# A change to a kernel

A Trainium2 kernel in Tile for eight cores. Each change is traced through the code before it is run; then its result is given, and at the end why.

## The inputs

From the reference program:

~~~python
kernel_name = 'mk_decoder_preln_d1_seqx_r8_1c11e7'
~~~

The reference program's inputs, by name, type and shape, before any split over the cores:

~~~text
x: bfloat16 [16, 256, 128]
ctx_1024: bfloat16 [16, 1601, 128]
L0_attn_Wqkv: bfloat16 [8, 24]
L0_attn_bqkv: bfloat16 [24]
L0_attn_Wr: bfloat16 [128, 128]
L0_attn_br: bfloat16 [128]
L0_xattn_W: bfloat16 [128, 128]
L0_xattn_b: bfloat16 [128]
L0_ffn_gate_w: bfloat16 [8, 128]
L0_ffn_gate_bias: bfloat16 [8]
L0_ffn_w1: bfloat16 [8, 256, 128]
L0_ffn_w2: bfloat16 [8, 128, 256]
L0_ffn_w3: bfloat16 [8, 256, 128]
L0_ffn_sw1: bfloat16 [256, 128]
L0_ffn_sw2: bfloat16 [128, 256]
L0_ffn_sw3: bfloat16 [256, 128]
~~~

## The kernel

This version passes the check below.

~~~python
import concourse.bass as bass
import concourse.tile as tile
from concourse import mybir
F32 = mybir.dt.float32
BF16 = mybir.dt.bfloat16
ALU = mybir.AluOpType
ACTF = mybir.ActivationFunctionType
AX = mybir.AxisListType
NB = 2
T = 512
M = 1601
NC_ = 13
LAST = 65
E = 8
EPS = 1e-5
def input_shard_spec():
    sh = (("core_a", "core_b", "hbm"), None, None)
    return {"x": sh, "ctx_1024": sh}
def dram(ap, offset, dims):
    return bass.AP(ap, offset, dims)
def kernel(tc, ins, outs):
    nc = tc.nc
    x, ctx = ins["x"], ins["ctx_1024"]
    Wqkv, bqkv, Wr, br = (ins["L0_attn_" + k] for k in ("Wqkv", "bqkv", "Wr", "br"))
    Wx, bx = ins["L0_xattn_W"], ins["L0_xattn_b"]
    gw, gb, w1, w2, w3, sw1, sw2, sw3 = (
        ins["L0_ffn_" + k] for k in ("gate_w", "gate_bias", "w1", "w2", "w3", "sw1", "sw2", "sw3"))
    out = outs[0]
    import contextlib
    with contextlib.ExitStack() as es:
        es.enter_context(tc.block(name="main", schedule_with_timeline_sim=True))
        cp = es.enter_context(tc.tile_pool(name="const", bufs=1))
        wk = es.enter_context(tc.tile_pool(name="work", bufs=2))
        p1 = es.enter_context(contextlib.ExitStack())
        ps_sc = p1.enter_context(tc.tile_pool(name="ps_sc", bufs=2, space=bass.MemoryType.PSUM))
        ps_t = p1.enter_context(tc.tile_pool(name="ps_t", bufs=2, space=bass.MemoryType.PSUM))
        ps_a = p1.enter_context(tc.tile_pool(name="ps_a", bufs=2, space=bass.MemoryType.PSUM))
        pools = {"sc": ps_sc, "t": ps_t, "a": ps_a}
        def sb(shape, dt, name):
            return cp.tile(shape, dt, name=name, tag=name)
        x_sb = sb([128, 4, 128], BF16, "x_sb")
        xv = x.rearrange("b (q p) d -> p (b q) d", p=128)
        nc.sync.dma_start(out=x_sb[:, 0:2, :], in_=xv[:, 0:2, :])
        wrep = sb([128, 24], BF16, "wrep")
        nc.scalar.dma_start(out=wrep[:], in_=dram(Wqkv, 0, [[0, 16], [24, 8], [1, 24]]))
        bq = sb([128, 2], BF16, "bq")
        nc.sync.dma_start(out=bq[:, 1:2], in_=dram(bqkv, 8, [[0, 16], [1, 8], [1, 1]]))
        nc.scalar.dma_start(out=bq[:, 0:1], in_=dram(bqkv, 0, [[0, 16], [1, 8], [1, 1]]))
        bv = sb([128, 8], BF16, "bv")
        nc.scalar.dma_start(out=bv[:], in_=dram(bqkv, 16, [[0, 128], [1, 8]]))
        nc.sync.dma_start(out=x_sb[:, 2:4, :], in_=xv[:, 2:4, :])
        wr = sb([128, 128], BF16, "wr")
        nc.sync.dma_start(out=wr[:], in_=Wr[:, :])
        brr = sb([128, 128], BF16, "brr")
        nc.vector.memset(brr[:], 0.0)
        nc.sync.dma_start(out=brr[0:1, :], in_=dram(br, 0, [[128, 1], [1, 128]]))
        bxc = sb([128, 1], BF16, "bxc")
        nc.sync.dma_start(out=bxc[:], in_=dram(bx, 0, [[1, 128], [1, 1]]))
        wxT = sb([128, 128], BF16, "wxT")
        nc.sync.dma_start_transpose(out=wxT[:], in_=Wx[:, :])
        gws = sb([8, 128], BF16, "gws")
        nc.sync.dma_start(out=gws[:], in_=gw[:, :])
        gbb = sb([128, 8], BF16, "gbb")
        nc.sync.dma_start(out=gbb[:], in_=dram(gb, 0, [[0, 128], [1, 8]]))
        ctx1 = [sb([128, NC_, 132], BF16, f"ctx1_{b}") for b in range(NB)]
        ctxT = [sb([128, NC_ * 128], BF16, f"ctxT{b}") for b in range(NB)]
        for b in range(NB):
            c = ctx1[b]
            nc.sync.dma_start_transpose(out=ctxT[b][:, 0:1600], in_=ctx[b, 0:1600, :])
            nc.sync.dma_start(out=ctxT[b][:, 1600:1601], in_=dram(ctx, (b * M + 1600) * 128, [[1, 128], [1, 1]]))
            nc.sync.dma_start(out=c[:, 0:12, 0:128],
                              in_=dram(ctx, b * M * 128, [[128, 128], [128 * 128, 12], [1, 128]]))
            nc.sync.dma_start(out=c[0:LAST, 12, 0:128],
                              in_=dram(ctx, (b * M + 1536) * 128, [[128, LAST], [1, 128]]))
        w1T = sb([128, 9, 256], BF16, "w1T")
        w3T = sb([128, 9, 256], BF16, "w3T")
        w2T = sb([128, 2, 9, 128], BF16, "w2T")
        for (dst, src, ssrc) in ((w1T, w1, sw1), (w3T, w3, sw3)):
            nc.sync.dma_start_transpose(out=dst[:, 0, :], in_=ssrc[:, :])
            nc.sync.dma_start_transpose(out=dst[:, 1:9, :].rearrange("p e i -> p (e i)"),
                                        in_=src.rearrange("e i d -> (e i) d"))
        for h in range(2):
            nc.sync.dma_start_transpose(out=w2T[:, h, 0, :], in_=sw2[:, h * 128:(h + 1) * 128])
            nc.sync.dma_start_transpose(out=w2T[:, h, 1:9, :].rearrange("p e d -> p (e d)"),
                                        in_=w2.rearrange("e d i -> (e d) i")[:, h * 128:(h + 1) * 128])
        wu = sb([128, 512], BF16, "wu")
        mhalf = sb([128, 4], F32, "mhalf")
        ident = sb([128, 128], BF16, "ident")
        hm = sb([128, 16], F32, "hm")
        bd = sb([128, 3, 16, 8], BF16, "bd")
        rm = sb([128, 4], F32, "rm")
        bqf = sb([128, 2], F32, "bqf")
        bxf = sb([128, 1], F32, "bxf")
        triu = sb([128, 128], BF16, "triu")
        tril = sb([128, 128], BF16, "tril")
        ones = sb([128, 128], BF16, "ones")
        v1 = sb([128, 4, 16, 9], BF16, "v1")
        perm = sb([128, 2, 2, 128], BF16, "perm")
        def const_first():
            nc.gpsimd.memset(mhalf[:], -0.5)
            nc.gpsimd.memset(hm[:], 1.0)
            nc.gpsimd.affine_select(out=hm[:], in_=hm[:], pattern=[[-8, 16]], compare_op=ALU.is_ge,
                                    fill=0.0, base=0, channel_multiplier=1)
            nc.gpsimd.affine_select(out=hm[:], in_=hm[:], pattern=[[8, 16]], compare_op=ALU.is_ge,
                                    fill=0.0, base=7, channel_multiplier=-1)
            nc.gpsimd.memset(ident[:], 1.0)
            nc.gpsimd.affine_select(out=ident[:], in_=ident[:], pattern=[[-1, 128]], compare_op=ALU.is_equal,
                                    fill=0.0, base=0, channel_multiplier=1)
            nc.gpsimd.memset(tril[:], 1.0)
            nc.gpsimd.affine_select(out=tril[:], in_=tril[:], pattern=[[1, 128]], compare_op=ALU.is_gt,
                                    fill=0.0, base=0, channel_multiplier=-1)
            nc.gpsimd.memset(v1[:, :, :, 8:9], 1.0)
        def const_more():
            nc.gpsimd.memset(ones[:], 1.0)
            nc.gpsimd.memset(triu[:], 1.0)
            nc.gpsimd.affine_select(out=triu[:], in_=triu[:], pattern=[[-1, 128]], compare_op=ALU.is_ge,
                                    fill=0.0, base=0, channel_multiplier=1)
        def const_last():
            for b in range(NB):
                nc.gpsimd.memset(ctx1[b][:, :, 128:129], 1.0)
                nc.gpsimd.memset(ctxT[b][:, M:], 0.0)
            nc.gpsimd.memset(perm[:], 1.0)
            nc.gpsimd.affine_select(out=perm[:], in_=perm[:], pattern=[[-1, 2], [128, 2], [-2, 128]], compare_op=ALU.is_equal,
                                    fill=0.0, base=0, channel_multiplier=1)
        vcopy = nc.vector.tensor_copy
        scopy = nc.scalar.copy
        def bd_build(q):
            nc.vector.tensor_tensor(out=bd[:, q],
                                    in0=wrep[:, q * 8:(q + 1) * 8].unsqueeze(1).to_broadcast([128, 16, 8]),
                                    in1=hm[:].unsqueeze(2).to_broadcast([128, 16, 8]), op=ALU.mult)
        def pst(shape, dt):
            return pools["t"].tile(shape, dt, name="pst", tag="pst")
        def psc():
            return pools["sc"].tile([128, 1024], F32, name="sc", tag="sc")
        def pacc(shape):
            return pools["a"].tile(shape, F32, name="pacc", tag="pacc")
        def ln_stats(xin, n, nm):
            st = wk.tile([128, n, 6], F32, name="st" + nm)
            mv = wk.tile([128, n, 2], F32, name="mv" + nm)
            rs = wk.tile([128, n, 1], F32, name="rs" + nm)
            for i in range(n):
                nc.vector.bn_stats(out=st[:, i, :], in_=xin[:, i, :])
            for i in range(n):
                nc.vector.bn_aggr(out=mv[:, i, :], in_=st[:, i, :])
            nc.vector.tensor_scalar(out=rs[:], in0=mv[:, :, 1:2], scalar1=EPS, scalar2=None, op0=ALU.add)
            nc.gpsimd.tensor_tensor(out=rs[:, :, 0], in0=rs[:, :, 0], in1=mhalf[:, 0:n], op=ALU.pow)
            return mv, rs
        def ln_apply(xin, xout, n, mv, rs):
            for i in range(n):
                nc.vector.tensor_scalar(out=xout[:, i, :], in0=xin[:, i, :], scalar1=mv[:, i, 0:1], scalar2=rs[:, i, :],
                                        op0=ALU.subtract, op1=ALU.mult)
        def layernorm(xin, xout, n, nm):
            ln_apply(xin, xout, n, *ln_stats(xin, n, nm))
        def transposes(dst, srcs, eng, pool):
            p = pool([128, 1024], BF16)
            w = 0
            for s in srcs:
                k = s.shape[0]
                nc.tensor.transpose(out=p[:, w:w + k], in_=s, identity=ident[0:k, 0:k])
                w += k
            eng(out=dst[:, 0:w], in_=p[:, 0:w])
        xn1 = sb([128, 4, 128], BF16, "xn1")
        xn1T = sb([128, T], BF16, "xn1T")
        qT = sb([128, T], BF16, "qT")
        kT = sb([128, T], BF16, "kT")
        kTm = sb([128, 4, T], BF16, "kTm")
        x1 = sb([128, 4, 128], F32, "x1")
        x2 = sb([128, 4, 128], F32, "x2")
        xn2T = sb([128, T], BF16, "xn2T")
        xn3T = sb([128, T], BF16, "xn3T")
        gwT = sb([128, 8], BF16, "gwT")
        def colsl(b):
            return slice(b * 256, b * 256 + 256)
        def sa_proj(b):
            cols = colsl(b)
            transposes(xn1T[:, cols], [xn1[:, 2 * b + i, :] for i in range(2)], vcopy, pst)
            p = pst([128, 512], F32)
            nc.tensor.matmul(p[:, 256:512], lhsT=bd[:, 1].rearrange("p h e -> p (h e)"), rhs=xn1T[:, cols],
                             start=True, stop=True, skip_group_check=True)
            nc.tensor.matmul(p[:, 0:256], lhsT=bd[:, 0].rearrange("p h e -> p (h e)"), rhs=xn1T[:, cols],
                             start=False, stop=True, skip_group_check=True)
            nc.vector.tensor_scalar(out=kT[:, cols], in0=p[:, 256:512], scalar1=bqf[:, 1:2], scalar2=None, op0=ALU.add)
            nc.scalar.activation(out=qT[:, cols], in_=p[:, 0:256], func=ACTF.Identity, bias=bqf[:, 0:1])
        def sa_mask(b, i):
            cols = colsl(b)
            nc.vector.tensor_scalar(out=kTm[:, i, cols], in0=kT[:, cols], scalar1=rm[:, i:i + 1], scalar2=None, op0=ALU.mult)
        def sa_v(b):
            pv = pst([128, 2, 128], F32)
            for i in range(2):
                t = 2 * b + i
                nc.tensor.matmul(pv[:, i, :], lhsT=xn1T[:, t * 128:(t + 1) * 128], rhs=bd[:, 2].rearrange("p h e -> p (h e)"),
                                 start=(i == 0), stop=True, skip_group_check=True)
            nc.vector.tensor_tensor(out=v1[:, 2 * b:2 * b + 2, :, 0:8], in0=pv[:].rearrange("p t (h e) -> p t h e", e=8),
                                    in1=bv[:].unsqueeze(1).unsqueeze(1).to_broadcast([128, 2, 16, 8]), op=ALU.add)
        po_sa = {}
        po_ca = {}
        def v_of(t):
            return v1[:, t].rearrange("p h e -> p (h e)")
        def sa_units(t):
            if t % 2:
                return [(t, a, c) for c in range(2) for a in range(2)]
            return [(t, a, None) for a in range(2)]
        def sa_heads(unit):
            t, a, c = unit
            b = t // 2
            for m in range(4):
                for n in range(2):
                    if c is None:
                        yield n * 512 + m * 128, m, 2 * a + n, 2 * b
                    else:
                        yield n * 512 + m * 128, 2 * c + m // 2, 2 * a + n, 2 * b + m % 2
        mask_turn = [0]
        def sa_S(unit):
            t, a, c = unit
            s = psc()
            for col, i, j, kb in sa_heads(unit):
                r = slice(32 * j, 32 * j + 32)
                nc.tensor.matmul(s[:, col:col + 128], lhsT=kTm[r, i, kb * 128:(kb + 1) * 128],
                                 rhs=qT[r, t * 128:(t + 1) * 128], start=(col % 512 == 0), stop=True, skip_group_check=True)
            pe = wk.tile([128, 1024], BF16, name="pexp", tag="pexp", bufs=4)
            nc.scalar.activation(out=pe[:], in_=s[:], func=ACTF.Exp, scale=float(8 ** -0.5))
            dg = pe[:].rearrange("p (m q) -> p m q", q=128)
            w = 8
            if c is not None:
                dg = dg[:, 1::2, :]
                w = 4
            if mask_turn[0] % 2 == 0:
                nc.vector.tensor_tensor(out=dg, in0=dg, in1=tril[:].unsqueeze(1).to_broadcast([128, w, 128]), op=ALU.mult)
            else:
                nc.gpsimd.affine_select(out=dg, in_=dg, pattern=[[0, w], [1, 128]],
                                        compare_op=ALU.is_gt, fill=0.0, base=0, channel_multiplier=-1)
            mask_turn[0] += 1
            return pe
        def sa_PV(unit, pe):
            t, a, c = unit
            b = t // 2
            if t not in po_sa:
                po_sa[t] = pacc([128, 512])
                po = po_sa[t]
                nc.tensor.matmul(po[:, 0:144], lhsT=triu[:], rhs=v_of(t), start=True, stop=False, skip_group_check=True)
                if t % 2 == 0:
                    nc.tensor.matmul(po[:, 0:144], lhsT=ones[:], rhs=v_of(t + 1), start=False, stop=False, skip_group_check=True)
            po = po_sa[t]
            for col, i, j, kb in sa_heads(unit):
                h = 4 * j + i
                hs = slice(9 * h, 9 * h + 9)
                nc.tensor.matmul(po[:, hs], lhsT=pe[:, col:col + 128], rhs=v_of(kb)[:, hs], start=False, stop=True,
                                 skip_group_check=True)
            nc.tensor.matmul(po[:, 256:512], lhsT=wu[:, 0:128], rhs=wu[:, 0:256], start=False, stop=True, skip_group_check=True)
        q2 = {}
        def chain_sa(t):
            tc_ = slice(t * 128, (t + 1) * 128)
            po3 = po_sa[t][:, 0:144].rearrange("p (h e) -> p h e", e=9)
            ri = wk.tile([128, 16, 1], F32, name="ri")
            nc.vector.reciprocal(out=ri[:], in_=po3[:, :, 8:9])
            on = wk.tile([128, 16, 8], BF16, name="on")
            nc.vector.tensor_tensor(out=on[:], in0=po3[:, :, 0:8], in1=ri[:].to_broadcast([128, 16, 8]), op=ALU.mult)
            oT = wk.tile([128, 128], BF16, name="oT")
            transposes(oT[:], [on[:].rearrange("p h e -> p (h e)")], vcopy, pst)
            x1p = pst([128, 1, 128], F32)
            nc.tensor.matmul(x1p[:, 0, :], lhsT=ident[:], rhs=x_sb[:, t, :], start=True, stop=False, skip_group_check=True)
            nc.tensor.matmul(x1p[:, 0, :], lhsT=ones[:], rhs=brr[:], start=False, stop=False, skip_group_check=True)
            nc.tensor.matmul(x1p[:, 0, :], lhsT=oT[:], rhs=wr[:], start=False, stop=True, skip_group_check=True)
            st = ln_stats(x1p, 1, "b")
            vcopy(out=x1[:, t, :], in_=x1p[:, 0, :])
            xn = wk.tile([128, 1, 128], BF16, name="xn2")
            ln_apply(x1[:, t:t + 1, :], xn[:], 1, *st)
            transposes(xn2T[:, tc_], [xn[:, 0, :]], vcopy, pst)
            p = pst([128, 128], F32)
            nc.tensor.matmul(p[:], lhsT=wxT[:], rhs=xn2T[:, tc_], start=True, stop=True)
            q2[t] = wk.tile([128, 128], BF16, name="q2", bufs=4)
            nc.vector.tensor_scalar(out=q2[t][:], in0=p[:], scalar1=bxf[:], scalar2=None, op0=ALU.add)
        def ca_units(t):
            return [(t, 0, 8), (t, 8, NC_)]
        def ca_S(unit):
            t, lo, hi = unit
            b = t // 2
            s = psc()
            for n, c in enumerate(range(lo, hi)):
                nc.tensor.matmul(s[:, n * 128:(n + 1) * 128], lhsT=ctxT[b][:, c * 128:(c + 1) * 128], rhs=q2[t][:],
                                 start=(n % 4 == 0), stop=True, skip_group_check=True)
            w = (hi - lo) * 128
            pe = wk.tile([128, 1024], BF16, name="pexp", tag="pexp", bufs=4)
            nc.scalar.activation(out=pe[:, 0:w], in_=s[:, 0:w], func=ACTF.Exp)
            return pe
        def ca_PV(unit, pe):
            t, lo, hi = unit
            b = t // 2
            if t not in po_ca:
                po_ca[t] = pacc([128, 132])
            po = po_ca[t]
            for n, c in enumerate(range(lo, hi)):
                k = 128 if c < 12 else LAST
                nc.tensor.matmul(po[:, 0:129], lhsT=pe[0:k, n * 128:(n + 1) * 128], rhs=ctx1[b][0:k, c, 0:129],
                                 start=(c == 0), stop=(c == NC_ - 1), skip_group_check=True)
        def chain_ca(t):
            po = po_ca[t]
            ri = wk.tile([128, 1], F32, name="ri2")
            nc.vector.reciprocal(out=ri[:], in_=po[:, 128:129])
            nc.vector.scalar_tensor_tensor(out=x2[:, t, :], in0=po[:, 0:128], scalar=ri[:],
                                           in1=x1[:, t, :], op0=ALU.mult, op1=ALU.add)
            xn = wk.tile([128, 1, 128], BF16, name="xn3")
            layernorm(x2[:, t:t + 1, :], xn[:], 1, "c")
            transposes(xn3T[:, t * 128:(t + 1) * 128], [xn[:, 0, :]], vcopy, pst)
        cb = sb([128, 4, 8], BF16, "cb")
        xe_t = [None, None]
        def gate(t, use_exp):
            pl = pst([128, 8], F32)
            nc.tensor.matmul(pl[:], lhsT=xn3T[:, t * 128:(t + 1) * 128], rhs=gwT[:], start=True, stop=True)
            S8 = [128, 8]
            mx = wk.tile([128, 1], F32, name="mx")
            ex = wk.tile(S8, F32, name="ex")
            sm = wk.tile([128, 1], F32, name="sm")
            if use_exp:
                nc.vector.tensor_reduce(out=mx[:], in_=pl[:], axis=AX.X, op=ALU.max, negate=True)
                nc.scalar.activation(out=ex[:], in_=pl[:], func=ACTF.Exp, bias=mx[:], accum_out=sm[:])
            else:
                nc.vector.tensor_reduce(out=mx[:], in_=pl[:], axis=AX.X, op=ALU.max)
                lg = wk.tile(S8, F32, name="lg")
                nc.vector.tensor_scalar(out=lg[:], in0=pl[:], scalar1=mx[:], scalar2=None, op0=ALU.subtract)
                th = wk.tile(S8, F32, name="th")
                nc.scalar.activation(out=th[:], in_=lg[:], func=ACTF.Tanh, scale=0.5)
                dn = wk.tile(S8, F32, name="dn")
                nc.vector.tensor_scalar(out=dn[:], in0=th[:], scalar1=-1.0, scalar2=1.0, op0=ALU.mult, op1=ALU.add)
                nc.vector.reciprocal(out=dn[:], in_=dn[:])
                nc.vector.scalar_tensor_tensor(out=ex[:], in0=th[:], scalar=1.0, in1=dn[:], op0=ALU.add, op1=ALU.mult)
                nc.vector.tensor_reduce(out=sm[:], in_=ex[:], axis=AX.X, op=ALU.add)
            bi = wk.tile(S8, F32, name="bi")
            nc.vector.scalar_tensor_tensor(out=bi[:], in0=gbb[:], scalar=sm[:], in1=ex[:], op0=ALU.mult, op1=ALU.add)
            rsm = wk.tile([128, 1], F32, name="rsm")
            nc.vector.reciprocal(out=rsm[:], in_=sm[:])
            m8 = wk.tile(S8, F32, name="m8")
            nc.vector.max(out=m8[:], in_=bi[:])
            scr = wk.tile(S8, F32, name="scr")
            nc.vector.tensor_scalar(out=scr[:], in0=ex[:], scalar1=rsm[:], scalar2=None, op0=ALU.mult)
            nc.vector.scalar_tensor_tensor(out=cb[:, t, :], in0=bi[:], scalar=m8[:, 1:2], in1=scr[:], op0=ALU.is_ge, op1=ALU.mult)
        def expand(b):
            cols = colsl(b)
            cbs = wk.tile([128, 8, 256], BF16, name="cbs")
            xe_t[b] = wk.tile([128, 8, 256], BF16, name="xe")
            for half in range(2):
                s = psc()
                for n in range(4):
                    e = 4 * half + n
                    for i in range(2):
                        nc.tensor.matmul(s[:, n * 256 + i * 128:n * 256 + (i + 1) * 128],
                                         lhsT=cb[:, 2 * b + i, e:e + 1].to_broadcast([128, 128]), rhs=ident[:],
                                         start=(n % 2 == 0 and i == 0), stop=True, skip_group_check=True)
                dst = cbs[:, 4 * half:4 * half + 4, :].rearrange("p e q -> p (e q)")
                (scopy if half == 0 else vcopy)(out=dst, in_=s[:])
                for n in range(0, 4, 2):
                    e = 4 * half + n
                    (nc.vector if half == 0 else nc.gpsimd).tensor_tensor(
                        out=xe_t[b][:, e:e + 2, :], in0=cbs[:, e:e + 2, :],
                        in1=xn3T[:, cols].unsqueeze(1).to_broadcast([128, 2, 256]), op=ALU.mult)
        yp = [None, None]
        hts = {}
        def ffn_h(b, e):
            cols = colsl(b)
            if (9 * b + e) % 3 == 2:
                g1, g3 = pst([128, 512], F32)[:], pst([128, 512], F32)[:]
            else:
                s = psc()
                g1, g3 = s[:, 0:512], s[:, 512:1024]
            xe = xn3T[:, cols] if e == 0 else xe_t[b][:, e - 1, :]
            for h in range(2):
                nc.tensor.matmul(g1[:, h * 256:(h + 1) * 256], lhsT=w1T[:, e, h * 128:(h + 1) * 128], rhs=xn3T[:, cols],
                                 start=(h == 0), stop=True, skip_group_check=True)
            for h in range(2):
                nc.tensor.matmul(g3[:, h * 256:(h + 1) * 256], lhsT=w3T[:, e, h * 128:(h + 1) * 128], rhs=xe,
                                 start=(h == 0), stop=True, skip_group_check=True)
            si = wk.tile([128, 512], BF16, name="si", bufs=3)
            nc.scalar.activation(out=si[:], in_=g1, func=ACTF.Silu)
            hT = wk.tile([128, 2, 256], BF16, name="hT", bufs=4)
            nc.vector.tensor_tensor(out=hT[:].rearrange("p h q -> p (h q)"), in0=si[:], in1=g3, op=ALU.mult)
            hts[b, e] = hT
        def residual_split(b):
            hl = wk.tile([128, 2, 2, 128], BF16, name="hl")
            xx = x2[:, 2 * b:2 * b + 2, :]
            nc.gpsimd.tensor_copy(out=hl[:, 0], in_=xx)
            nc.gpsimd.tensor_tensor(out=hl[:, 1], in0=xx, in1=hl[:, 0], op=ALU.subtract)
            return hl
        def ffn_y(b, e):
            hT = hts[b, e]
            if e == 0:
                yp[b] = pacc([128, 2, 128])
                hl = residual_split(b)
                for i in range(2):
                    for t in range(2):
                        for z in range(2):
                            nc.tensor.matmul(yp[b][:, i, :], lhsT=perm[:, i, t, :], rhs=hl[:, z, t, :],
                                             start=(i == 0 and t == 0 and z == 0), stop=False, skip_group_check=True)
            for h in range(2):
                for i in range(2):
                    nc.tensor.matmul(yp[b][:, i, :], lhsT=hT[:, h, i::2], rhs=w2T[:, h, e, :],
                                     start=False, stop=(e == 8 and h == 1), skip_group_check=True)
        yo = [sb([128, 2, 128], BF16, f"yo{b}") for b in range(NB)]
        def ffn_post(b):
            vcopy(out=yo[b][:], in_=yp[b][:])
        every = [sb([128, 8, 256], BF16, f"every{b}") for b in range(NB)]
        ov = out.rearrange("(r b) (p q) d -> b p r (q d)", r=8, q=2)
        def send(cc, b):
            cc.remote_dma_broadcast_einops(every[b][:], yo[b][:].rearrange("p a d -> p (a d)"),
                                           remote_sem=cc.sems[b], repeat="R p f -> S p R f")
        def recv(cc, b):
            cc.wait_inc(cc.sems[b], 16, acquire=[every[b][:]])
            nc.sync.dma_start(out=ov[b], in_=every[b][:])
        def small_prep():
            p = pst([128, 8], BF16)
            nc.tensor.transpose(out=p[:], in_=gws[:], identity=ident[0:8, 0:8])
            vcopy(out=gwT[:], in_=p[:])
        EN = mybir.EngineType
        warm = wk.tile([128, 1], F32, name="warm")
        with tc.manual_schedule(engines={EN.DVE, EN.Pool}):
            nc.vector.memset(wu[:], 0.0)
            nc.scalar.activation(out=warm[:], in_=wu[:, 0:1], func=ACTF.Exp)
            for r in range(4):
                p = psc()
                for z in range(2):
                    nc.tensor.matmul(p[:, z * 512:(z + 1) * 512], lhsT=wu[:, 0:128], rhs=wu[:], start=True, stop=True)
            const_first()
            x0, x1b = x_sb[:, 0:2, :], x_sb[:, 2:4, :]
            st0 = ln_stats(x0, 2, "a")
            nc.vector.tensor_reduce(out=rm[:], in_=hm[:].rearrange("p (j i) -> p i j", i=4), axis=AX.X, op=ALU.add)
            bd_build(1)
            bd_build(0)
            ln_apply(x0, xn1[:, 0:2, :], 2, *st0)
            const_more()
            nc.vector.tensor_copy(out=bqf[:], in_=bq[:])
            bd_build(2)
            sa_proj(0)
            sa_mask(0, 0)
            sa_mask(0, 1)
            sa_v(0)
            st1 = ln_stats(x1b, 2, "a")
            sa_mask(0, 2)
            sa_mask(0, 3)
            const_last()
            ln_apply(x1b, xn1[:, 2:4, :], 2, *st1)
            nc.vector.tensor_copy(out=bxf[:], in_=bxc[:])
        units = []
        for t in (1, 0, 3, 2):
            units += [("sa",) + u for u in sa_units(t)]
        for t in (1, 0, 3, 2):
            units += [("ca",) + u for u in ca_units(t)]
        pes = {}
        def front(k):
            st, u = units[k][0], units[k][1:]
            pes[k] = (sa_S if st == "sa" else ca_S)(u)
        def back(k):
            st, u = units[k][0], units[k][1:]
            (sa_PV if st == "sa" else ca_PV)(u, pes.pop(k))
            if k + 1 == len(units) or units[k + 1][:2] != units[k][:2]:
                if st == "sa":
                    chain_sa(u[0])
                else:
                    chain_ca(u[0])
                    if u[0] < 2:
                        gate(u[0], True)
                    if u[0] == 0:
                        expand(0)
        front(0)
        n = len(units)
        for k in range(n):
            if k == 1:
                sa_proj(1)
                for i in range(4):
                    sa_mask(1, i)
                sa_v(1)
            if k == 4:
                small_prep()
            if k >= 1:
                back(k - 1)
            if k + 1 < n:
                front(k + 1)
        back(n - 1)
        seq = [(0, e) for e in range(9)] + [(1, e) for e in range(9)]
        for k, (b, e) in enumerate(seq):
            ffn_h(b, e)
            if k == 6:
                for n, (u, v) in enumerate(((w1T[0:1, 8, 255:256], w3T[0:1, 8, 255:256]),
                                            (w2T[0:1, 0, 8, 127:128], w2T[0:1, 1, 8, 127:128]),
                                            (ctxT[0][0:1, 0:1], ctxT[1][0:1, 0:1]),
                                            (wxT[0:1, 0:1], hts[b, e - 2][0:1, 0, 0:1]))):
                    for z in range(2):
                        nc.gpsimd.tensor_tensor(out=every[z][0:1, 0, n:n + 1], in0=u, in1=v, op=ALU.mult)
                cc = es.enter_context(tc.collective(replica_groups=[list(range(8))], shared_outs=[e[:] for e in every], sems=2))
            if k >= 2:
                ffn_y(*seq[k - 2])
            if k == 2:
                gate(3, False)
                gate(2, False)
            if k == 9:
                expand(1)
            if k == 11:
                ffn_post(0)
                send(cc, 0)
        ffn_y(1, 7)
        ffn_y(1, 8)
        ffn_post(1)
        send(cc, 1)
        recv(cc, 0)
        recv(cc, 1)
~~~

## The check

Each version is built for the chip and then run in the instruction-level simulator with its race detector on. The run must end, and the outputs must be finite and agree with the reference within bounds. A version can fail by a data race, a semaphore race, a deadlock, NaN or inf, wrong values, a read of memory that it has not written, or a refusal by the build. The simulator fills memory that was never written with NaN and refuses most reads of bytes that still belong to an earlier tile. Tile gives a tile its slot at its first write; tiles of one tag take their slots in the order in which the code first writes them, while other ready work may be reordered; a deadlock over slots is found when the kernel is built. The race detector takes semaphore waits and drains, with what follows from them, as order. Queue order serves between TensorE's matmuls and transposes, except in the row-tile case below; on another engine it does not order a compute instruction's write after an earlier compute instruction's read, whatever the distance. It also counts as data races, when nothing orders them, two engines on one PSUM bank and 32-partition quadrant, reads included; two matmuls from different row tiles of one tiling mode into one bank and quadrant; and two Pool instructions in which different Q7 cores both read or both write the same 16 partitions, the cores being counted from each operand's start partition. A wait on an engine's compute instruction covers its earlier compute instructions. Most reads of SBUF or PSUM bytes last written under another tensor's name are refused, padding included.

## Change 1, to the kernel above

~~~diff
--- before.py
+++ after.py
@@ -109,8 +109,9 @@
             nc.gpsimd.memset(tril[:], 1.0)
             nc.gpsimd.affine_select(out=tril[:], in_=tril[:], pattern=[[1, 128]], compare_op=ALU.is_gt,
                                     fill=0.0, base=0, channel_multiplier=-1)
+            nc.gpsimd.memset(qTq[:], 0.0)
+        def const_more():
             nc.gpsimd.memset(v1[:, :, :, 8:9], 1.0)
-        def const_more():
             nc.gpsimd.memset(ones[:], 1.0)
             nc.gpsimd.memset(triu[:], 1.0)
             nc.gpsimd.affine_select(out=triu[:], in_=triu[:], pattern=[[-1, 128]], compare_op=ALU.is_ge,
@@ -164,6 +165,7 @@
         qT = sb([128, T], BF16, "qT")
         kT = sb([128, T], BF16, "kT")
         kTm = sb([128, 4, T], BF16, "kTm")
+        qTq = sb([128, 4, T], BF16, "qTq")
         x1 = sb([128, 4, 128], F32, "x1")
         x2 = sb([128, 4, 128], F32, "x2")
         xn2T = sb([128, T], BF16, "xn2T")
@@ -184,6 +186,11 @@
         def sa_mask(b, i):
             cols = colsl(b)
             nc.vector.tensor_scalar(out=kTm[:, i, cols], in0=kT[:, cols], scalar1=rm[:, i:i + 1], scalar2=None, op0=ALU.mult)
+        def sa_quad(b, eng):
+            cols = colsl(b)
+            for j in range(4):
+                r = slice(32 * j, 32 * j + 32)
+                eng(out=qTq[r, j, cols], in_=qT[r, cols])
         def sa_v(b):
             pv = pst([128, 2, 128], F32)
             for i in range(2):
@@ -197,33 +204,22 @@
         def v_of(t):
             return v1[:, t].rearrange("p h e -> p (h e)")
         def sa_units(t):
+            b = t // 2
             if t % 2:
-                return [(t, a, c) for c in range(2) for a in range(2)]
-            return [(t, a, None) for a in range(2)]
-        def sa_heads(unit):
-            t, a, c = unit
-            b = t // 2
-            for m in range(4):
-                for n in range(2):
-                    if c is None:
-                        yield n * 512 + m * 128, m, 2 * a + n, 2 * b
-                    else:
-                        yield n * 512 + m * 128, 2 * c + m // 2, 2 * a + n, 2 * b + m % 2
+                return [(t, ((i, 2 * b), (i, 2 * b + 1))) for i in range(4)]
+            return [(t, ((i, 2 * b), (i + 1, 2 * b))) for i in (0, 2)]
         mask_turn = [0]
         def sa_S(unit):
-            t, a, c = unit
+            t, parts = unit
             s = psc()
-            for col, i, j, kb in sa_heads(unit):
-                r = slice(32 * j, 32 * j + 32)
-                nc.tensor.matmul(s[:, col:col + 128], lhsT=kTm[r, i, kb * 128:(kb + 1) * 128],
-                                 rhs=qT[r, t * 128:(t + 1) * 128], start=(col % 512 == 0), stop=True, skip_group_check=True)
+            for n, (i, kb) in enumerate(parts):
+                nc.tensor.matmul(s[:, n * 512:(n + 1) * 512], lhsT=kTm[:, i, kb * 128:(kb + 1) * 128],
+                                 rhs=qTq[:, :, t * 128:(t + 1) * 128], start=True, stop=True)
             pe = wk.tile([128, 1024], BF16, name="pexp", tag="pexp", bufs=4)
             nc.scalar.activation(out=pe[:], in_=s[:], func=ACTF.Exp, scale=float(8 ** -0.5))
-            dg = pe[:].rearrange("p (m q) -> p m q", q=128)
-            w = 8
-            if c is not None:
-                dg = dg[:, 1::2, :]
-                w = 4
+            n0 = t % 2
+            w = 8 - 4 * n0
+            dg = pe[:, n0 * 512:].rearrange("p (m q) -> p m q", q=128)
             if mask_turn[0] % 2 == 0:
                 nc.vector.tensor_tensor(out=dg, in0=dg, in1=tril[:].unsqueeze(1).to_broadcast([128, w, 128]), op=ALU.mult)
             else:
@@ -232,25 +228,24 @@
             mask_turn[0] += 1
             return pe
         def sa_PV(unit, pe):
-            t, a, c = unit
-            b = t // 2
+            t, parts = unit
             if t not in po_sa:
-                po_sa[t] = pacc([128, 512])
+                po_sa[t] = pacc([128, 144])
                 po = po_sa[t]
-                nc.tensor.matmul(po[:, 0:144], lhsT=triu[:], rhs=v_of(t), start=True, stop=False, skip_group_check=True)
+                nc.tensor.matmul(po[:], lhsT=triu[:], rhs=v_of(t), start=True, stop=False, skip_group_check=True)
                 if t % 2 == 0:
-                    nc.tensor.matmul(po[:, 0:144], lhsT=ones[:], rhs=v_of(t + 1), start=False, stop=False, skip_group_check=True)
+                    nc.tensor.matmul(po[:], lhsT=ones[:], rhs=v_of(t + 1), start=False, stop=False, skip_group_check=True)
             po = po_sa[t]
-            for col, i, j, kb in sa_heads(unit):
-                h = 4 * j + i
-                hs = slice(9 * h, 9 * h + 9)
-                nc.tensor.matmul(po[:, hs], lhsT=pe[:, col:col + 128], rhs=v_of(kb)[:, hs], start=False, stop=True,
-                                 skip_group_check=True)
-            nc.tensor.matmul(po[:, 256:512], lhsT=wu[:, 0:128], rhs=wu[:, 0:256], start=False, stop=True, skip_group_check=True)
+            for n, (i, kb) in enumerate(parts):
+                for j in range(4):
+                    col = n * 512 + j * 128
+                    hs = slice(9 * (4 * j + i), 9 * (4 * j + i) + 9)
+                    nc.tensor.matmul(po[:, hs], lhsT=pe[:, col:col + 128], rhs=v_of(kb)[:, hs], start=False, stop=True,
+                                     skip_group_check=True)
         q2 = {}
         def chain_sa(t):
             tc_ = slice(t * 128, (t + 1) * 128)
-            po3 = po_sa[t][:, 0:144].rearrange("p (h e) -> p h e", e=9)
+            po3 = po_sa[t][:].rearrange("p (h e) -> p h e", e=9)
             ri = wk.tile([128, 16, 1], F32, name="ri")
             nc.vector.reciprocal(out=ri[:], in_=po3[:, :, 8:9])
             on = wk.tile([128, 16, 8], BF16, name="on")
@@ -430,9 +425,10 @@
             bd_build(2)
             sa_proj(0)
             sa_mask(0, 0)
+            sa_quad(0, nc.gpsimd.tensor_copy)
+            st1 = ln_stats(x1b, 2, "a")
             sa_mask(0, 1)
             sa_v(0)
-            st1 = ln_stats(x1b, 2, "a")
             sa_mask(0, 2)
             sa_mask(0, 3)
             const_last()
@@ -464,6 +460,7 @@
         for k in range(n):
             if k == 1:
                 sa_proj(1)
+                sa_quad(1, nc.gpsimd.tensor_copy)
                 for i in range(4):
                     sa_mask(1, i)
                 sa_v(1)
@@ -478,12 +475,12 @@
         for k, (b, e) in enumerate(seq):
             ffn_h(b, e)
             if k == 6:
-                for n, (u, v) in enumerate(((w1T[0:1, 8, 255:256], w3T[0:1, 8, 255:256]),
-                                            (w2T[0:1, 0, 8, 127:128], w2T[0:1, 1, 8, 127:128]),
-                                            (ctxT[0][0:1, 0:1], ctxT[1][0:1, 0:1]),
-                                            (wxT[0:1, 0:1], hts[b, e - 2][0:1, 0, 0:1]))):
-                    for z in range(2):
-                        nc.gpsimd.tensor_tensor(out=every[z][0:1, 0, n:n + 1], in0=u, in1=v, op=ALU.mult)
+                late = wk.tile([1, 6], BF16, name="late")
+                for n, u in enumerate((w1T[0:1, 8, 255:256], w3T[0:1, 8, 255:256], w2T[0:1, 0, 8, 127:128],
+                                       w2T[0:1, 1, 8, 127:128], ctxT[0][0:1, 0:1], ctxT[1][0:1, 0:1])):
+                    nc.gpsimd.tensor_tensor(out=late[:, n:n + 1], in0=u, in1=hts[0, 4][0:1, 0, 0:1], op=ALU.mult)
+                for z in range(2):
+                    nc.gpsimd.tensor_copy(out=every[z][0:1, 0, 0:6], in_=late[:])
                 cc = es.enter_context(tc.collective(replica_groups=[list(range(8))], shared_outs=[e[:] for e in every], sems=2))
             if k >= 2:
                 ffn_y(*seq[k - 2])
~~~

### Trace

**Step 1. Hunks in order.**
- H1: `const_first` gains `nc.gpsimd.memset(qTq[:], 0.0)`; the memset of `v1[:, :, :, 8:9]` moves into `const_more`.
- H2: a new const tile `qTq` [128, 4, 512] BF16, 4096 bytes per partition.
- H3: `sa_quad(b, eng)`, four copies `qTq[r, j, cols]` from `qT[r, cols]`, with start partitions 0, 32, 64, 96.
- H4: `sa_units` and `sa_S` use two K=128, N=512 matmuls per unit instead of eight K=32 ones; the slice `dg` changes.
- H5: `sa_PV` takes a `pacc` of [128, 144], new loops, and loses the dummy matmul on columns 256:512; `chain_sa` reads the whole tile.
- H6: `sa_quad(0, nc.gpsimd.tensor_copy)` after `sa_mask(0, 0)`; `st1` moves earlier.
- H7: `sa_quad(1, ...)` on Pool at k == 1.
- H8: the gating products go through `late` [1, 6], then two copies into `every`.

**Step 2. Is `qTq` known and written before it is read?** `const_first` is a closure called in the manual schedule, after `qTq = sb(...)` has run. The memset covers all 128 × 4 × 512 elements. `qT` is written by `nc.scalar.activation(out=qT[:, cols] ...)` in `sa_proj`, ahead of `sa_quad` both times. No read of unwritten bytes arises. The sum of listed const and work tiles is far below the usable partition, so 4 KiB more is no concern.

**Step 3. Are the scores the same?** For t = 1: parts (i,0), (i,1), i = 0..3. The matmul contracts 128 rows of `kTm[:, i, ...]` with `qTq[:, :, 128:256]`. Column block j of `qTq` is non-zero only in rows 32j..32j+31, and `kTm[:, i]` keeps only head i of each quadrant, so block j holds head 4j+i. `sa_PV` uses `col = n * 512 + j * 128` and head `4 * j + i`, which agrees. For t = 0: units ((0,0),(1,0)) and ((2,0),(3,0)) cover all sixteen heads. For t = 3: kb is 2, then 3, again sixteen heads twice.

Masking: at odd t the second half has kb = 2b+1 = t, the diagonal; `n0 = 1`, `w = 4`, `dg = pe[:, 512:]`. At even t, both halves have kb = t, and w = 8. The values match the former ones.

**Step 4. PSUM.** Each matmul writes 512 fp32, one whole bank, with `start=True`; `psc` spans two banks, so neither start clears the other's bits. In `po`, the triu matmul starts over columns 0:144 and everything later accumulates inside these columns. The dropped matmul touched only columns nobody reads. The row-tiled writes are gone. The PSUM page's one-bank limit is kept.

**Step 5. Could the moved code lock?** Pool order: `const_first`, pow of st0, `const_more`, four copies, pow of st1, `const_last`. The copies need ACT's `qT`, which needs PE, which needs `xn1` from DVE and pow st0. All lie earlier. DVE's st1 statistics need only `x1b`, and `ln_apply` on it comes after pow st1. Tags such as "sta" have two slots for st0 and st1. No cycle forms. Unit counts stay 4 and 2, and `units[k][:2]` still compares stage and t.

**Step 6. The `late` hunk.** At k = 6, (b, e) is (0, 6), so `hts[0, 4]` is the tile formerly read by `hts[b, e - 2]`. hT has four slots, now holding e = 3..6, so it is live. Each of the six weight and context slices is still read. `wxT` is no longer read, but `hts[0, 4]` descends from `chain_sa`'s matmul on it through `q2`. All operands start at partition 0 and are SBUF. This hunk closes.

**Step 7. Are the memset of `qTq` and the copies ordered on Pool?** The copy for j = 1 begins at partition 32. Counted from its start, core 0 writes 32-47, while core 2 wrote these partitions in the memset. The GPSIMD page of the Trainium skill warns that successive Pool instructions do not hold the cores together. Here the pow of st0 follows the memset on Pool, DVE's `ln_apply` waits for the pow, and PE and ACT follow; the copy waits for ACT. A wait covers earlier Pool instructions, so this pair is ordered.

**Step 8. What of the other Pool neighbours?** Between pow st0 and the copies stands `const_more`: memsets of `v1`, `ones`, `triu`, then an `affine_select` on `triu`, all over 128 partitions. Does the chain into `qT` wait on any of them? `sa_proj(0)` uses `bd`, `xn1T`, `ident` and `bqf`, none from `const_more`. So the chain into `qT` puts no wait between core 2 writing 32-47 for `triu` and core 0 writing 32-47 for copy j = 1. Different bytes are touched, so a dependency on tiles gives no edge.

The check counts different Q7 cores that both read or both write the same 16 partitions; it includes read against read, which points at partitions rather than overlapping bytes.

**Step 9. After the copies.** The pow of st1 reads and writes `rs` on 128 partitions, core 2 on 32-47. It waits for DVE's add, which depends on `x1b` and not on any copy. Again that wait does not order copy j = 1 (core 0) before it; j = 2 and j = 3 are alike on 64-95 and 96-127. Copies against one another are clean: each takes its own 32 partitions. `sa_quad(1)` stands beside full-width `affine_select` masks of `pe`, with the cores shifted in the same way. Formerly every Pool operand started at partition 0, so cores and partitions always agreed.

**Step 10. Weighing.** Values, PSUM use, slots and the collective's gating hold up. What remains is Pool copies at start partitions 32, 64 and 96 beside full-width Pool work with no wait in between from the chains traced, first against the `triu` select. The doubt is whether the detector also asks for common bytes, in which case Step 7's chain would carry the version. As the rule is worded, a data race is the forecast.

Verdict before the run: it fails with a data race (chance of passing: 35 in 100).

### Result

The version passed the check.

## Why change 1 passed

A near version was refused by the build:

~~~text
ValueError: I-980: Engine Pool is invalid for TensorScalarPtr instruction. Must be DVE. A scalar_tensor_tensor runs only on the Vector engine (DVE), and the compiler refuses the program. Use nc.vector.scalar_tensor_tensor
~~~

From that version to this one:

~~~diff
--- before.py
+++ after.py
@@ -476,10 +476,10 @@
             ffn_h(b, e)
             if k == 6:
-                for n, (u, v) in enumerate(((w1T[0:1, 8, 255:256], w3T[0:1, 8, 255:256]),
-                                            (w2T[0:1, 0, 8, 127:128], w2T[0:1, 1, 8, 127:128]),
-                                            (ctxT[0][0:1, 0:1], ctxT[1][0:1, 0:1]))):
-                    for z in range(2):
-                        nc.gpsimd.scalar_tensor_tensor(out=every[z][0:1, 0, n:n + 1], in0=u, scalar=x2[0:1, 2, 0:1], in1=v,
-                                                       op0=ALU.mult, op1=ALU.mult)
+                late = wk.tile([1, 6], BF16, name="late")
+                for n, u in enumerate((w1T[0:1, 8, 255:256], w3T[0:1, 8, 255:256], w2T[0:1, 0, 8, 127:128],
+                                       w2T[0:1, 1, 8, 127:128], ctxT[0][0:1, 0:1], ctxT[1][0:1, 0:1])):
+                    nc.gpsimd.tensor_tensor(out=late[:, n:n + 1], in0=u, in1=hts[0, 4][0:1, 0, 0:1], op=ALU.mult)
+                for z in range(2):
+                    nc.gpsimd.tensor_copy(out=every[z][0:1, 0, 0:6], in_=late[:])
                 cc = es.enter_context(tc.collective(replica_groups=[list(range(8))], shared_outs=[e[:] for e in every], sems=2))
             if k >= 2:
~~~

The gating products at k == 6 are where the near version broke the build. The near version issued `nc.gpsimd.scalar_tensor_tensor(... scalar=x2[0:1, 2, 0:1] ...)`; the message says "Engine Pool is invalid for TensorScalarPtr instruction. Must be DVE". That rule comes from the message. The passing version uses `nc.gpsimd.tensor_tensor` for six products into `late`, then two `nc.gpsimd.tensor_copy`, both forms that the build accepted.

The gating survives the rewrite. Each product reads one transposed tile and `hts[0, 4]`, and both writes of `every[z][0:1, 0, 0:6]` read all of `late`, so they follow the six products. `wxT` is covered through `hts[0, 4]`, which descends from `q2`.

The other risk is the shifted Pool copies in `sa_quad`. The only Pool instruction that writes the same bytes under other cores is `nc.gpsimd.memset(qTq[:], 0.0)`. The pow of st0 follows it, DVE's `ln_apply` needs that pow, PE and ACT follow, and the copies read ACT's `qT`; a wait on the pow covers the memset. The `triu` select and the pow of st1 touch other tiles. By the check's wording such pairs count when nothing orders them, so likely a wait stands there too; the run does not state this, and no chip run is shown.

The trace in hindsight. Step 10 went wrong in its inference: the chains that Steps 8 and 9 trace give no wait, but that does not show that none stands there. "The check counts different Q7 cores that both read or both write the same 16 partitions; it includes read against read, which points at partitions rather than overlapping bytes" agrees with the check as worded. The `triu` select, the copies into `qTq[r, j, cols]` and the pow on `rs` share no bytes. Step 10 also named the doubt whether common bytes are needed; Step 7's chain orders the one pair with common bytes, memset and copies.

Step 6 checked start partitions and memory of the new gating lines but not whether Pool accepts the opcodes, which is where the near version failed. Its statements about `hts[0, 4]` and the four hT slots, e = 3 to 6, recount correctly. Steps 3 to 5 also hold.

To carry over. When Pool copies start at partitions 32, 64 or 96, first find the Pool accesses that read or write the same 16 partitions under other cores, both reads or both writes, whatever the bytes, and what orders them. When gating arithmetic is put on Pool, check that the opcode itself is allowed there.
